# Completion signalling for the K/V scaling stage: separate semaphores for GpSimd's per-pair scaling and the Vector engine's final V scaling, with the matching waits before the score matmuls

A Trainium2 kernel in raw Bass, reviewed for correctness before it was run.

## The reference

~~~python
import numpy as np
import jax
import jax.numpy as jnp
def _softmax(x, axis=-1):
    return jax.nn.softmax(x, axis=axis)
def _gelu(x):
    return jax.nn.gelu(x, approximate=True)
def _silu(x):
    return jax.nn.silu(x)
def _sigmoid(x):
    return jax.nn.sigmoid(x)
def _layernorm(x, axis=-1, eps=1e-5):
    m = jnp.mean(x, axis=axis, keepdims=True)
    v = jnp.var(x, axis=axis, keepdims=True)
    return (x - m) / jnp.sqrt(v + eps)
def _scatter_add(tgt, idx, src, axis=0):
    return tgt.at[idx].add(src)
def _segment_sum(src, seg, n):
    return jax.ops.segment_sum(src, seg, n)
kernel_name = 'mk_conv_preact_d1_conv_nchw256_46dfaa'
def setup_inputs(seed: int = 0):
    np.random.seed(seed)
    _w = jnp.asarray
    def _rec_inputs():
        import jax
        import jax.numpy as jnp
        _gk = jax.random.key(seed)
        x = -0.000125 + 0.9999 * jax.random.normal(jax.random.fold_in(_gk, 1), (8, 256, 128, 128), jnp.float32)
        return x
    x = _rec_inputs()
    def _L0_conv_setup():
        import jax, jax.numpy as jnp
        import numpy as np
        N_FEATS = 256
        N_HEAD = 8
        EPS_LN = 1e-05
        def sine_pos_embed(h, w, num_pos_feats, dtype=jnp.float32):
            eps = 1e-06
            scale = 2.0 * np.pi
            temperature = 10000.0
            y = (jnp.arange(1, h + 1, dtype=dtype) / (h + eps) * scale)[:, None, None]
            x = (jnp.arange(1, w + 1, dtype=dtype) / (w + eps) * scale)[None, :, None]
            dim_t = jnp.arange(num_pos_feats, dtype=dtype)
            dim_t = temperature ** (2.0 * jnp.floor(dim_t / 2.0) / num_pos_feats)
            def interleave(t):
                return jnp.stack((jnp.sin(t[..., 0::2]), jnp.cos(t[..., 1::2])), axis=-1).reshape(t.shape[:-1] + (num_pos_feats,))
            py = jnp.broadcast_to(interleave(y / dim_t), (h, w, num_pos_feats))
            px = jnp.broadcast_to(interleave(x / dim_t), (h, w, num_pos_feats))
            return jnp.concatenate((py, px), axis=-1)
        def _ln(t, g, b, eps=EPS_LN):
            mu = jnp.mean(t, axis=-1, keepdims=True)
            var = jnp.var(t, axis=-1, keepdims=True)
            return (t - mu) * jax.lax.rsqrt(var + eps) * g + b
        key = jax.random.key(seed)
        ks = jax.random.split(key, 4)
        b, c, h, w = (8, N_FEATS, 128, 128)
        d_k = c // N_HEAD
        s = 0.02
        return dict(x=jax.random.normal(ks[0], (b, c, h, w), jnp.float32), Wq=jax.random.normal(ks[1], (c, c), jnp.float32) * s, bq=jnp.zeros((c,), jnp.float32), Wk=jax.random.normal(ks[2], (c, c), jnp.float32) * s, bk=jnp.zeros((c,), jnp.float32), Wv=jax.random.normal(ks[3], (c, c), jnp.float32) * s, bv=jnp.zeros((c,), jnp.float32), gK=jnp.ones((N_HEAD, d_k), jnp.float32), bK=jnp.zeros((N_HEAD, d_k), jnp.float32), gV=jnp.ones((N_HEAD, d_k), jnp.float32), bV=jnp.zeros((N_HEAD, d_k), jnp.float32), g_ln=jnp.ones((c,), jnp.float32), b_ln=jnp.zeros((c,), jnp.float32))
    _L0_conv_all = _L0_conv_setup()
    _L0_conv_in = {k: v for k, v in _L0_conv_all.items() if k in ('Wq', 'bq', 'Wk', 'bk', 'Wv', 'bv', 'gK', 'bK', 'gV', 'bV', 'g_ln', 'b_ln', )}
    del _L0_conv_all
    return {
        "x": x,
        "L0_conv_Wq": _L0_conv_in["Wq"],
        "L0_conv_bq": _L0_conv_in["bq"],
        "L0_conv_Wk": _L0_conv_in["Wk"],
        "L0_conv_bk": _L0_conv_in["bk"],
        "L0_conv_Wv": _L0_conv_in["Wv"],
        "L0_conv_bv": _L0_conv_in["bv"],
        "L0_conv_gK": _L0_conv_in["gK"],
        "L0_conv_bK": _L0_conv_in["bK"],
        "L0_conv_gV": _L0_conv_in["gV"],
        "L0_conv_bV": _L0_conv_in["bV"],
        "L0_conv_g_ln": _L0_conv_in["g_ln"],
        "L0_conv_b_ln": _L0_conv_in["b_ln"],
    }
def reference(x, L0_conv_Wq, L0_conv_bq, L0_conv_Wk, L0_conv_bk, L0_conv_Wv, L0_conv_bv, L0_conv_gK, L0_conv_bK, L0_conv_gV, L0_conv_bV, L0_conv_g_ln, L0_conv_b_ln):
    import jax
    import jax.numpy as jnp
    def _L0_conv_ref(x, Wq, bq, Wk, bk, Wv, bv, gK, bK, gV, bV, g_ln, b_ln):
        import jax, jax.numpy as jnp
        import numpy as np
        N_FEATS = 256
        N_HEAD = 8
        EPS_LN = 1e-05
        def sine_pos_embed(h, w, num_pos_feats, dtype=jnp.float32):
            eps = 1e-06
            scale = 2.0 * np.pi
            temperature = 10000.0
            y = (jnp.arange(1, h + 1, dtype=dtype) / (h + eps) * scale)[:, None, None]
            x = (jnp.arange(1, w + 1, dtype=dtype) / (w + eps) * scale)[None, :, None]
            dim_t = jnp.arange(num_pos_feats, dtype=dtype)
            dim_t = temperature ** (2.0 * jnp.floor(dim_t / 2.0) / num_pos_feats)
            def interleave(t):
                return jnp.stack((jnp.sin(t[..., 0::2]), jnp.cos(t[..., 1::2])), axis=-1).reshape(t.shape[:-1] + (num_pos_feats,))
            py = jnp.broadcast_to(interleave(y / dim_t), (h, w, num_pos_feats))
            px = jnp.broadcast_to(interleave(x / dim_t), (h, w, num_pos_feats))
            return jnp.concatenate((py, px), axis=-1)
        def _ln(t, g, b, eps=EPS_LN):
            mu = jnp.mean(t, axis=-1, keepdims=True)
            var = jnp.var(t, axis=-1, keepdims=True)
            return (t - mu) * jax.lax.rsqrt(var + eps) * g + b
        b, c, h, w = x.shape
        d_k = c // N_HEAD
        n = h * w
        pos = sine_pos_embed(h, w, c // 2, dtype=x.dtype).reshape(1, n, c)
        xs = jnp.transpose(x, (0, 2, 3, 1)).reshape(b, n, c)
        qk_in = xs + pos
        def proj(t, W, bias):
            return (t @ W.T + bias).reshape(b, n, N_HEAD, d_k).transpose(0, 2, 1, 3)
        q = proj(qk_in, Wq, bq)
        k = proj(qk_in, Wk, bk)
        v = proj(xs, Wv, bv)
        k = _ln(k, gK[None, :, None, :], bK[None, :, None, :])
        v = _ln(v, gV[None, :, None, :], bV[None, :, None, :])
        scores = jnp.einsum('bhnd,bhne->bhde', k, v) / n
        out = jnp.einsum('bhnd,bhde->bhne', q, scores)
        out = out.transpose(0, 2, 1, 3).reshape(b, n, c)
        out = out + out
        out = _ln(out, g_ln, b_ln)
        return jnp.transpose(out.reshape(b, h, w, c), (0, 3, 1, 2))
    def _gn(v, G=32, eps=1e-5):
        B_, C_, H_, W_ = v.shape
        g = v.reshape(B_, G, C_ // G, H_, W_)
        m = jnp.mean(g, axis=(2, 3, 4), keepdims=True)
        s = jnp.var(g, axis=(2, 3, 4), keepdims=True)
        return ((g - m) / jnp.sqrt(s + eps)).reshape(v.shape)
    def _ln_c(v, eps=1e-6):
        m = jnp.mean(v, axis=1, keepdims=True)
        s = jnp.var(v, axis=1, keepdims=True)
        return (v - m) / jnp.sqrt(s + eps)
    def _ln_t(v, eps=1e-5):
        m = jnp.mean(v, axis=-1, keepdims=True)
        s = jnp.var(v, axis=-1, keepdims=True)
        return (v - m) / jnp.sqrt(s + eps)
    def _to_tokens(v):
        B_, C_, H_, W_ = v.shape
        return v.reshape(B_, C_, H_ * W_).transpose(0, 2, 1)
    def _from_tokens(t, like):
        B_, C_, H_, W_ = like.shape
        return t.transpose(0, 2, 1).reshape(B_, C_, H_, W_)
    x = x + _L0_conv_ref(_gn(x), L0_conv_Wq, L0_conv_bq, L0_conv_Wk, L0_conv_bk, L0_conv_Wv, L0_conv_bv, L0_conv_gK, L0_conv_bK, L0_conv_gV, L0_conv_bV, L0_conv_g_ln, L0_conv_b_ln)
    return x
_drawn_inputs = setup_inputs
def setup_inputs(seed=0):
    import zlib
    import numpy as np
    out = dict(_drawn_inputs(seed))
    spreads = {'L0_conv_bq': (0.0, 0.1),
     'L0_conv_bk': (0.0, 0.1),
     'L0_conv_bv': (0.0, 0.1),
     'L0_conv_gK': (1.0, 0.2),
     'L0_conv_bK': (0.0, 0.1),
     'L0_conv_gV': (1.0, 0.2),
     'L0_conv_bV': (0.0, 0.1),
     'L0_conv_g_ln': (1.0, 0.2),
     'L0_conv_b_ln': (0.0, 0.1)}
    factors = {}
    for name, (base, spread) in spreads.items():
        noise = np.random.default_rng([zlib.crc32(name.encode()), seed]).standard_normal(out[name].shape)
        drawn = base * np.exp(spread * noise) if base else spread * noise
        out[name] = jnp.asarray(drawn.astype(out[name].dtype))
    for name, factor in factors.items():
        out[name] = (out[name] * factor).astype(out[name].dtype)
    return out
~~~

## The kernel before

This version failed with a semaphore race:

~~~text
SemaphoreRace: DVE (I-1043) increments semaphore 128:k_scaled from 126 to 127 and is not ordered after PE (I-3544)'s wait for it >= 122, which can be met by Pool (I-2860) (incremented it to 121), Pool (I-2861) (incremented it to 122) and also by Pool (I-2860) (incremented it to 121) and this update: on hardware the wait may pass after either.
~~~

Parts that the change does not touch are left out, as marked.

~~~python
from contextlib import ExitStack
import concourse.bass as bass
from concourse import mybir
ALU = mybir.AluOpType
ACT = mybir.ActivationFunctionType
F32 = mybir.dt.float32
F16 = mybir.dt.float16
AX = mybir.AxisListType
P = 128
B = 8
C = 256
CH = C // P
W = 128
ROWS = 128
NPIX = ROWS * W
HEADS = 8
DK = C // HEADS
HPC = HEADS // CH
GTILES = 4
GPIX = GTILES * W
GROUPS = ROWS // GTILES
PAIRS = 2 * GROUPS
SPARE = 4
SLOTS = GROUPS + SPARE
NGROUPS = B * GROUPS
HALF = ROWS // 2
EPS = 1e-5
KVR = 4
VROW = C + 1 + C + 1
WBOUND = 64.0
MBOUND = 32768.0
CONSTS = [("ident", P), ("blk8", P), ("pos", 2 * P), ("lrot", P), ("lone", P), ("mask", P), ("sel", HALF), ("ones", P)]
CAT = {}
# ... lines 34 to 37 left out
NCONST = _at
NKEPT = CAT["pos"][1]
# ... lines 40 to 47 left out
def ends(g):
    return (isinstance(g, int) and g == 0, isinstance(g, int) and g == GROUPS - 1)
def build(nc, x, Wq, bq, Wk, bk, Wv, bv, gK, bK, gV, bV, g_ln, b_ln, consts, y):
    with ExitStack() as ctx:
        def sb(name, shape, dt=F32):
            return ctx.enter_context(nc.sbuf_tensor(name, shape, dt))
        def sem(name):
            return ctx.enter_context(nc.semaphore(name))
# ... lines 56 to 74 left out
        lo = [sb(f"lo{i}", [P, CH, GPIX], F16) for i in range(2)]
        kv = [sb(f"kv{i}", [P, 2, VROW]) for i in range(KVR)]
        sq = [sb(f"sq{i}", [P, 2 * 2 * C]) for i in range(2)]
        ssum = sb("ssum", [P, 4, 2 * 2 * HEADS])
        std = sb("std", [P, 4, 2 * 2 * HEADS])
        rstd = sb("rstd", [P, 4, 2 * 2 * HEADS])
        stats = sb("stats", [P, CH, GROUPS, 6])
        obn = sb("obn", [P, 2, GTILES, 6])
# ... lines 83 to 99 left out
        z = [s[:].rearrange("p (t c) -> p t c", t=GTILES) for s in sq]
        wout = [t[:].rearrange("p a b -> p (a b)")[:, 0:CH * GPIX].rearrange("p (c t) -> p c t", c=CH) for t in kv[0:2]]
        TEMP_SLOT = SLOTS - 12
        flat = xr[:].rearrange("p s c t -> p (s c t)")[:, TEMP_SLOT * CH * GPIX:]
        def temp(i, n):
            return flat[:, i * 1024:i * 1024 + n]
        wk_in = temp(0, 2 * C).rearrange("p (j c) -> p j c", j=CH)
        wv_in = temp(1, 2 * C).rearrange("p (j c) -> p j c", j=CH)
# ... lines 108 to 111 left out
        wc = temp(6, 1024).rearrange("p (c d) -> p c d", c=CH)
        lmat = temp(7, CH * P).rearrange("p (j d) -> p j d", j=CH)
        lone_g = temp(8, CH * P).rearrange("p (j d) -> p j d", j=CH)
        bias_c = temp(9, 2 * C)
        bq_rep = temp(10, CH * P).rearrange("p (j d) -> p j d", j=CH)
        cst_setup = temp(11, NCONST - NKEPT)
        m_cent = sq[0][:, 0:3 * C].rearrange("p (m c) -> p m c", m=3)
        s_gain = sq[1][:, 0:CH * P].rearrange("p (j d) -> p j d", j=CH)
        bias_hi = sq[1][:, CH * P:CH * P + P].bitcast(F16)
        ps = ctx.enter_context(nc.psum_tensor("ps", [P, 8, 512], F32))
        kv_ps = [ps[:, 2 * i:2 * i + 2, :] for i in range(2)]
        o_ps = [ps[:, 2 * i:2 * i + 2, :].rearrange("p a (t c) -> p (a t) c", t=2) for i in range(2)]
        s_ps = [ps[:, 4 + j, 0:P + 1] for j in range(CH)]
        t_ps = [ps[:, 4 + 2 * i:6 + 2 * i, :] for i in range(2)]
        def const(name):
            a, b_ = CAT[name]
            return cst[:, a:b_] if b_ <= NKEPT else cst_setup[:, a - NKEPT:b_ - NKEPT]
        ident = const("ident")
        pos = const("pos").rearrange("p (c t) -> p c t", c=CH)
        params_loaded = sem("params_loaded")
        loaded = [sem(f"loaded{i}") for i in range(4)]
        stored = [sem(f"stored{i}") for i in range(2)]
        setup_dve = sem("setup_dve")
        setup_pe = sem("setup_pe")
        setup_pool = sem("setup_pool")
        max_ready = sem("max_ready")
        wc_ready = sem("wc_ready")
        lmat_ready = sem("lmat_ready")
        ring_free = sem("ring_free")
        stats_done = sem("stats_done")
        gn_dve = sem("gn_dve")
        gn_pe = sem("gn_pe")
        gn_act = sem("gn_act")
        u_ready = sem("u_ready")
        hi_ready = sem("hi_ready")
        lo_ready = sem("lo_ready")
        kv_proj = sem("kv_proj")
        kv_evac = sem("kv_evac")
        squared = sem("squared")
        k_ones = sem("k_ones")
        summed = sem("summed")
        std_ready = sem("std_ready")
        rstd_ready = sem("rstd_ready")
        k_scaled = sem("k_scaled")
        scored = sem("scored")
        sums_done = sem("sums_done")
        kv_free = sem("kv_free")
        mix_dve = sem("mix_dve")
        mix_pe = sem("mix_pe")
        o_ready = sem("o_ready")
        obn_ready = sem("obn_ready")
        ovar_ready = sem("ovar_ready")
        ostd_ready = sem("ostd_ready")
        orstd_ready = sem("orstd_ready")
        z_ready = sem("z_ready")
        t_ready = sem("t_ready")
        w_ready = sem("w_ready")
        y_ready = sem("y_ready")
        x_dram = x.rearrange("b (c p) (k r) w -> b k p c (r w)", p=P, k=GROUPS)
        y_dram = y.rearrange("b (c p) (k r) w -> b k p c (r w)", p=P, k=GROUPS)
        def dram_group(t, n):
            if isinstance(n, int):
                return t[n // GROUPS, n % GROUPS]
            return t[bass.ds(n // GROUPS, 1), bass.ds(n % GROUPS, 1)].rearrange("a k p c t -> p (a k c) t")
        def ring_group(n):
            if isinstance(n, int):
                return xr[:, n % SLOTS]
            return xr[:, bass.ds(n % SLOTS, 1)].rearrange("p a c t -> p (a c) t")
        def wait_parts_free(eng, b, phase, g):
            if phase == 0:
                if not (isinstance(g, int) and g < 2):
                    eng.wait_ge(kv_proj, PAIRS * b + 2 * g - 2)
            elif isinstance(g, int) and g < 2:
                eng.wait_ge(kv_proj, PAIRS * b + PAIRS)
            else:
                eng.wait_ge(o_ready, GROUPS * b + g - 1)
        block = ctx.enter_context(nc.Block())
        @block.sync
        def _(sp):
            def load(n, q):
                if not isinstance(n, int) or n >= 4:
                    sp.wait_ge(loaded[q], (n - q) // 4 * 16)
                sp.dma_start(ring_group(n), dram_group(x_dram, n)).then_inc(loaded[q], 16)
            def store(m, q):
                sp.wait_ge(y_ready, m + 1)
                sp.dma_start(dram_group(y_dram, m), ring_group(m)).then_inc(stored[q % 2], 16)
            def store_and_refill(m, q):
# ... lines 199 to 231 left out
        def _(dve):
# ... lines 233 to 241 left out
            dve.memset(zero16[:], 0.0)
            for t in kv:
                ins = dve.memset(t[:], 1.0)
            ins.then_inc(kv_free, 1)
# ... lines 246 to 248 left out
            link(dve.tensor_copy(wt, ps[:, 0:CH, :]))
            wt_h = wt.rearrange("p c (h d) -> p c h d", d=DK)
            hm = small[:, 0:32].rearrange("p (c h) -> p c h", c=CH)
            link(dve.tensor_reduce(hm, wt_h, AX.X, ALU.add))
            link(dve.tensor_scalar(small[:, 0:32], small[:, 0:32], -1.0 / DK, None, ALU.mult))
            for c in range(CH):
                ins = dve.tensor_tensor(wc[:, c, :].rearrange("p (h d) -> p h d", d=DK), wt_h[:, c],
                                        hm[:, c, :].unsqueeze(2).broadcast_to([P, 16, DK]), ALU.add)
            link(ins)
            bias_h = bias_in.rearrange("p (h d) -> p h d", d=DK)
            link(dve.tensor_reduce(small[:, 0:16], bias_h, AX.X, ALU.add))
            link(dve.tensor_scalar(small[:, 0:16], small[:, 0:16], -1.0 / DK, None, ALU.mult))
            link(dve.tensor_tensor(bias_c.rearrange("p (h d) -> p h d", d=DK), bias_h,
                                   small[:, 0:16].unsqueeze(2).broadcast_to([P, 16, DK]), ALU.add))
            link(dve.memset(small[:], 0.0))
            def absmax(col, src):
                return dve.tensor_reduce(small[:, col:col + 1], src, AX.XY, ALU.max, apply_absolute_value=True)
            absmax(0, wc)
            absmax(1, wq_in)
# ... lines 268 to 274 left out
            link(dve.tensor_scalar(small[:, 8:16], max_all[:], 1e-12, None, ALU.max))
            link(dve.scalar_tensor_tensor(small[:, 16:17], small[:, 10:11], float(DK) ** 0.5, small[:, 11:12], ALU.mult, ALU.add))
            link(dve.scalar_tensor_tensor(small[:, 17:18], small[:, 12:13], float(DK) ** 0.5, small[:, 13:14], ALU.mult, ALU.add))
            link(dve.tensor_scalar(small[:, 16:18], small[:, 16:18], 1e-3, None, ALU.max))
            link(dve.tensor_tensor(small[:, 18:19], small[:, 16:17], small[:, 17:18], ALU.mult))
            link(dve.tensor_tensor(small[:, 19:20], small[:, 18:19], small[:, 9:10], ALU.mult))
            link(dve.reciprocal(small[:, 20:21], small[:, 8:9]))
            link(dve.reciprocal(small[:, 21:22], small[:, 19:20]))
            link(dve.tensor_scalar(small[:, 22:23], small[:, 20:21], WBOUND, None, ALU.mult))
            link(dve.tensor_scalar(small[:, 23:24], small[:, 21:22], MBOUND / (2 * DK), None, ALU.mult))
            link(dve.tensor_scalar(small[:, 24:25], small[:, 23:24], 1.0 / NPIX, None, ALU.mult))
            link(dve.tensor_scalar(eps[:, 1:2], small[:, 22:23], small[:, 22:23], EPS, ALU.mult, ALU.mult))
            link(dve.tensor_scalar(eps[:, 2:3], small[:, 23:24], small[:, 23:24], EPS / 4, ALU.mult, ALU.mult))
            link(dve.tensor_scalar(wc, wc, small[:, 22:23], None, ALU.mult))
            link(dve.tensor_scalar(bias_c, bias_c, small[:, 22:23], None, ALU.mult))
            dve.tensor_copy(wkv_hi[:], wc).then_inc(wc_ready, 1)
            dve.wait_ge(wc_ready, 1)
            link(dve.tensor_tensor(wkv_lo[:], wc, wkv_hi[:], ALU.subtract))
            for j in range(CH):
                ins = dve.tensor_scalar(lone_g[:, j, :], const("lone"), cols[:, 1, j:j + 1], None, ALU.mult)
            link(ins)
            for j in range(CH):
                dve.scalar_tensor_tensor(lmat[:, j, :], const("lrot"), cols[:, 0, j:j + 1], lone_g[:, j, :], ALU.mult, ALU.add)
            for j in range(CH):
                dve.tensor_copy(bq_rep[:, j, :], cols[:, 2, j:j + 1].broadcast_to([P, P]))
                for t, o in ((gvm, 0), (bvm, C)):
                    ins = dve.tensor_tensor(t[:, j, :], gv_in[:, o + j * P:o + (j + 1) * P], const("mask"), ALU.mult)
            ins.then_inc(lmat_ready, 1)
            dve.wait_ge(setup_pe, 2)
# ... lines 304 to 311 left out
            for j in range(CH):
                dve.tensor_scalar(wql[:, j, :], ps[:, 5 + j, 0:C], small[:, 24:25], None, ALU.mult)
                ins = dve.tensor_scalar(bql[:, j, :], ps[:, 5 + j, C:C + P], small[:, 24:25], None, ALU.mult)
            link(ins)
            dve.drain().then_inc(ring_free, 1)
            def group_stats(b, g, q, chunks=range(CH)):
                n = GROUPS * b + g
                dve.wait_ge(loaded[q], (n - q) // 4 * 16 + 16)
                for c in chunks:
                    if isinstance(g, int):
                        dst = stats[:, c, g, :]
                    else:
                        dst = stats[:, c, bass.ds(g, 1), :].rearrange("p a s -> p (a s)")
                    dve.bn_stats(dst, ring_group(n)[:, c, :]).then_inc(stats_done, 1)
            def group_norm(b):
                G = 8
# ... lines 328 to 336 left out
                dve.wait_ge(gn_dve, G * b + 3)
                dve.tensor_tensor(gsq[:], gdev[:], gdev[:], ALU.mult).then_inc(gn_dve, 1)
                dve.wait_ge(gn_dve, G * b + 4)
                dve.tensor_tensor(gvar[:], gsq[:], mv[:, :, 1], ALU.add).then_inc(gn_dve, 1)
# ... lines 341 to 343 left out
            def group_shift(b):
                G = 8
                dve.scalar_tensor_tensor(gshift[:], gmean[:], -1.0, grstd[:], ALU.mult, ALU.mult).then_inc(gn_dve, 1)
                dve.wait_ge(kv_free, b + 1)
                dve.wait_ge(gn_dve, G * b + 7)
# ... lines 349 to 352 left out
            def normalise(b, g, par):
                H = 2 * GROUPS * b + g
                if not (isinstance(g, int) and g < 2):
                    dve.wait_ge(hi_ready, H - 1)
                xg = ring_group(GROUPS * b + g)
                for c in range(CH):
                    ins = dve.tensor_scalar(u[par][:, c, :], xg[:, c, :], gmean[:, c:c + 1], grstd[:, c:c + 1],
                                            ALU.subtract, ALU.mult)
                ins.then_inc(u_ready, 1)
            def low_part(b, g, par):
                H = 2 * GROUPS * b + g
# ... lines 364 to 366 left out
            def evacuate(b, p, q):
                Pn = PAIRS * b + p
                dve.wait_ge(kv_proj, Pn + 1)
                if not (isinstance(p, int) and p < KVR):
                    dve.wait_ge(scored, Pn - KVR + 1)
                dst = kv[q][:].rearrange("p t (a c) -> p t a c", a=2)[:, :, :, 0:C]
                src = kv_ps[q % 2].rearrange("p t (a c) -> p t a c", a=2)
                add = kv_add[:].rearrange("p (a c) -> p a c", a=2).unsqueeze(1).broadcast_to([P, 2, 2, C])
                dve.tensor_tensor(dst, src, add, ALU.add).then_inc(kv_evac, 1)
            def sum_squares(b, p, q):
                Pn = PAIRS * b + p
                dve.wait_ge(squared, Pn + 1)
                dve.tensor_reduce(ssum[:, q, :], sq[q % 2][:].rearrange("p (h d) -> p h d", d=DK),
                                  AX.X, ALU.add).then_inc(summed, 1)
            def inverse_std(b, p, q):
                Pn = PAIRS * b + p
                dve.wait_ge(std_ready, Pn + 1)
                dve.reciprocal(rstd[:, q, :], std[:, q, :]).then_inc(rstd_ready, 1)
            def phase1_group(b, g, par):
                p, q = 2 * g, 2 * par
                first, last = ends(g)
                if last:
                    evacuate(b, p, q)
                    inverse_std(b, p - 2, (q + 2) % 4)
                    sum_squares(b, p - 1, (q + 3) % 4)
                    inverse_std(b, p - 1, (q + 3) % 4)
                    sum_squares(b, p, q)
                    inverse_std(b, p, q)
                    evacuate(b, p + 1, q + 1)
                    sum_squares(b, p + 1, q + 1)
                    inverse_std(b, p + 1, q + 1)
                    scale_v(b, p + 1, q + 1)
                    return
                normalise(b, g + 1, 1 - par)
                evacuate(b, p, q)
                if not first:
                    inverse_std(b, p - 2, (q + 2) % 4)
                low_part(b, g + 1, 1 - par)
                if not first:
                    sum_squares(b, p - 1, (q + 3) % 4)
                evacuate(b, p + 1, q + 1)
                if not first:
                    inverse_std(b, p - 1, (q + 3) % 4)
                sum_squares(b, p, q)
            def scale_v(b, p, q):
                dve.wait_ge(rstd_ready, PAIRS * b + p + 1)
                v = kv[q][:, :, C + 1:2 * C + 1].rearrange("p t (h d) -> p t h d", d=DK)
                r = rstd[:, q, :].rearrange("p (t a h) -> p t a h", t=2, a=2)
                dve.tensor_tensor(v, v, r[:, :, 1, :].unsqueeze(3).broadcast_to([P, 2, HEADS, DK]), ALU.mult
                                  ).then_inc(k_scaled, 1)
            def mix(b, meanwhile):
                N = 6
                dve.wait_ge(sums_done, b + 1)
                for j in range(CH):
                    v0, one = (1, 0) if j == 0 else (0, P)
                    dve.tensor_tensor(s_gain[:, j, :], s_ps[j][:, v0:v0 + P], gvm[:, j, :], ALU.mult)
                    ins = dve.tensor_copy(mmean[:, j:j + 1], s_ps[j][:, one:one + 1])
                ins.then_inc(mix_dve, 1)
                dve.wait_ge(mix_dve, N * b + 1)
                for j in range(CH):
                    ins = dve.scalar_tensor_tensor(sprime[:, j, :], bvm[:, j, :], mmean[:, j:j + 1], s_gain[:, j, :],
                                                   ALU.mult, ALU.add)
                ins.then_inc(mix_dve, 1)
                meanwhile()
                dve.wait_ge(mix_pe, b + 1)
                m_ps = ps[:, 0:3, 0:C]
                dve.tensor_reduce(mmean[:, 0:3], m_ps, AX.X, ALU.add).then_inc(mix_dve, 1)
                dve.wait_ge(mix_dve, N * b + 3)
                for i in range(3):
                    ins = dve.scalar_tensor_tensor(m_cent[:, i, :], mmean[:, i:i + 1].broadcast_to([P, C]), -1.0 / C,
                                                   m_ps[:, i, :], ALU.mult, ALU.add)
                ins.then_inc(mix_dve, 1)
                dve.wait_ge(mix_dve, N * b + 4)
                dve.tensor_copy(m_hi[:, 0:2, :], m_cent[:, 0:2, :])
                dve.tensor_copy(m_hi[0:1, 2, :], m_cent[0:1, 2, :])
                dve.tensor_copy(bias_hi[32:33, :],
                                m_cent[32:33, 2, :]).then_inc(mix_dve, 1)
                dve.wait_ge(mix_dve, N * b + 5)
                dve.tensor_tensor(m_lo[:], m_cent[:, 0:2, :], m_hi[:, 0:2, :], ALU.subtract)
                dve.tensor_tensor(m_hi[32:33, 2, :], m_cent[32:33, 2, :],
                                  bias_hi[32:33, :],
                                  ALU.subtract).then_inc(mix_dve, 1)
                dve.wait_ge(mix_dve, N * b + 6)
            def with_positions(b, g, par):
                H = 2 * GROUPS * b + GROUPS + g
                dve.wait_ge(lo_ready, H - 1)
                xg = ring_group(GROUPS * b + g)
                row = bass.ds(g * GTILES, GTILES)
                add0 = posb[:, 0, row].unsqueeze(2).broadcast_to([P, GTILES, W])
                add1 = posb[:, 1, :].unsqueeze(1).broadcast_to([P, GTILES, W])
                for c, add in ((0, add0), (1, add1)):
                    ins = dve.scalar_tensor_tensor(u[par][:, c, :].rearrange("p (r w) -> p r w", w=W),
                                                   xg[:, c, :].rearrange("p (r w) -> p r w", w=W),
                                                   grstd[:, c:c + 1], add, ALU.mult, ALU.add)
                ins.then_inc(u_ready, 1)
            def out_stats(b, g, par, between):
# ... lines 463 to 476 left out
            def phase2_four(b, it, more, first=False, last=False):
                for h in range(4):
                    g = 4 * it + h
                    stat = more and not (first and h < 2)
                    if not (last and h >= 2):
                        with_positions(b, g + 2, h % 2)
                    if stat:
# ... lines 484 to 510 left out
        def _(act):
            def high_part(b, phase, g, par):
                H = 2 * GROUPS * b + GROUPS * phase + g
# ... lines 514 to 516 left out
            def square(b, p, q):
                Pn = PAIRS * b + p
                act.wait_ge(kv_evac, Pn + 1)
                if not (isinstance(p, int) and p < 2):
                    act.wait_ge(summed, Pn - 1)
                act.activation(sq[q % 2][:].rearrange("p (a c) -> p a c", c=C),
                               kv[q][:].rearrange("p t (a c) -> p (t a) c", a=2)[:, :, 0:C],
                               ACT.Square).then_inc(squared, 1)
            def ones_in_k(b, p, q):
                Pn = PAIRS * b + p
                act.wait_ge(squared, Pn + 1)
                k31 = kv[q][:, :, 0:C].rearrange("p t (h d) -> p t h d", d=DK)[:, :, :, DK - 1]
                act.copy(k31, eps[:, 3:4].unsqueeze(1).broadcast_to([P, 2, HEADS])).then_inc(k_ones, 1)
            def kv_std(b, p, q):
                Pn = PAIRS * b + p
                act.wait_ge(summed, Pn + 1)
                act.activation(std[:, q, :], ssum[:, q, :], ACT.Sqrt, bias=eps[:, 1:2], scale=1.0 / DK).then_inc(std_ready, 1)
            def phase1_group(b, g, par):
                p, q = 2 * g, 2 * par
                first, last = ends(g)
                if not last:
                    high_part(b, 0, g + 1, 1 - par)
                square(b, p, q)
                if not first:
                    kv_std(b, p - 1, (q + 3) % 4)
                ones_in_k(b, p, q)
                if last:
                    kv_std(b, p, q)
                square(b, p + 1, q + 1)
                if not last:
                    kv_std(b, p, q)
                ones_in_k(b, p + 1, q + 1)
            def normalise_out(b, g, par):
                Gn = GROUPS * b + g
                act.wait_ge(ovar_ready, Gn + 1)
                act.activation(ostd[:, par, :], omv[:, par, :, 1], ACT.Sqrt, bias=eps[:, 2:3]).then_inc(ostd_ready, 1)
                act.wait_ge(orstd_ready, Gn + 1)
                if not (isinstance(g, int) and g < 2):
                    act.wait_ge(t_ready, Gn - 1)
                for t in range(GTILES):
                    ins = act.activation(z[par][:, t, :], o_ps[par][:, t, :], ACT.Copy, scale=orstd[:, par, t:t + 1])
                ins.then_inc(z_ready, 1)
            def gain_bias(b, g, par):
                Gn = GROUPS * b + g
                act.wait_ge(t_ready, Gn + 1)
                if not (isinstance(g, int) and g < 2):
                    act.wait_ge(y_ready, Gn - 1)
                for c in range(CH):
                    ins = act.activation(wout[par][:, c, :], t_ps[par][:, c, :], ACT.Identity,
                                         bias=cols[:, 4, c:c + 1], scale=cols[:, 3, c:c + 1])
                ins.then_inc(w_ready, 1)
            def phase2_group(b, g, par):
                if not (isinstance(g, int) and g >= GROUPS - 2):
                    high_part(b, 1, g + 2, par)
                if not (isinstance(g, int) and g < 2):
                    gain_bias(b, g - 2, par)
                normalise_out(b, g, par)
            with act.Fori(0, B) as b:
                act.wait_ge(gn_pe, 2 * b + 2)
                act.activation(gstd[:], ps[:, 0, 2:2 + CH], ACT.Sqrt, bias=eps[:, 0:1]).then_inc(gn_act, 1)
                high_part(b, 0, 0, 0)
                sweep(act, phase1_group, b)
                kv_std(b, PAIRS - 1, 3)
                high_part(b, 1, 0, 0)
                high_part(b, 1, 1, 1)
                sweep(act, phase2_group, b, head=4)
                gain_bias(b, GROUPS - 2, 0)
                gain_bias(b, GROUPS - 1, 1)
        @block.gpsimd
        def _(pool):
            pool.wait_ge(max_ready, 1)
            pool.partition_all_reduce(max_all[:], max_in[:], P, bass.bass_isa.ReduceOp.max).then_inc(setup_pool, 1)
            def scale_pair(b, p, q):
                Pn = PAIRS * b + p
                pool.wait_ge(rstd_ready, Pn + 1)
                r = rstd[:, q, :].rearrange("p (t a h) -> p t a h", t=2, a=2)
                k = kv[q][:, :, 0:C].rearrange("p t (h d) -> p t h d", d=DK)[:, :, :, 0:DK - 1]
                pool.tensor_tensor(k, k, r[:, :, 0, :].unsqueeze(3).broadcast_to([P, 2, HEADS, DK - 1]), ALU.mult
                                   ).then_inc(k_scaled, 1)
                if isinstance(p, int) and p == PAIRS - 1:
                    return
                v = kv[q][:, :, C + 1:2 * C + 1].rearrange("p t (h d) -> p t h d", d=DK)
                pool.tensor_tensor(v, v, r[:, :, 1, :].unsqueeze(3).broadcast_to([P, 2, HEADS, DK]), ALU.mult
                                   ).then_inc(k_scaled, 1)
            def low_part(b, g, par):
                H = 2 * GROUPS * b + GROUPS + g
                pool.wait_ge(hi_ready, H + 1)
                wait_parts_free(pool, b, 1, g)
                pool.tensor_tensor(lo[par][:], u[par][:], hi[par][:], ALU.subtract).then_inc(lo_ready, 1)
            def residual(b, g, par):
                Gn = GROUPS * b + g
                pool.wait_ge(w_ready, Gn + 1)
                xg = ring_group(GROUPS * b + g)
                pool.tensor_tensor(xg, xg, wout[par], ALU.add).then_inc(y_ready, 1)
            def phase2_group(b, g, par):
                if not (isinstance(g, int) and g >= GROUPS - 2):
                    low_part(b, g + 2, par)
                if not (isinstance(g, int) and g < 2):
                    residual(b, g - 2, par)
            def ones_beside_v():
                one = eps[:, 3:4].unsqueeze(1).broadcast_to([P, 4, 1])
                for i in range(2):
                    ins = pool.tensor_tensor(kv[i][:].rearrange("p t (a c) -> p (t a) c", a=2)[:, :, C:C + 1],
                                             one, one, ALU.mult)
                ins.then_inc(kv_free, 1)
            with pool.Fori(0, B) as b:
                for q in range(4):
                    scale_pair(b, q, q)
                with pool.Fori(1, PAIRS // 4 - 1) as i:
                    for q in range(4):
                        scale_pair(b, 4 * i + q, q)
                for q in range(4):
                    scale_pair(b, PAIRS - 4 + q, q)
                low_part(b, 0, 0)
                low_part(b, 1, 1)
                sweep(pool, phase2_group, b)
                residual(b, GROUPS - 2, 0)
                residual(b, GROUPS - 1, 1)
                pool.wait_ge(y_ready, GROUPS * b + GROUPS)
                ones_beside_v()
        @block.tensor
        def _(pe):
            pe.wait_ge(params_loaded, 16 * 14)
            for c in range(CH):
                for i, w in enumerate((wk_in, wv_in)):
                    for j in range(CH):
                        mm = pe.transpose(ps[:, c, i * C + j * P:i * C + (j + 1) * P], w[:, j, c * P:(c + 1) * P], ident)
            mm.then_inc(setup_pe, 1)
            pe.wait_ge(wc_ready, 1)
            pe.matmul(ps[:, 2, 0:C], pos[:, 1, :], wc[:, 1, 0:C], start=True, stop=True)
            for h in range(2):
                for d in range(2):
                    mm = pe.matmul(ps[d * HALF:(d + 1) * HALF, 3 + h, 0:C], pos[:, 0, h * HALF:(h + 1) * HALF],
                                   wc[:, 0, 0:C], start=True, stop=True)
            mm.then_inc(setup_pe, 1)
            pe.wait_ge(lmat_ready, 1)
            for j in range(CH):
                pe.matmul(ps[:, 5 + j, 0:C], lmat[:, j, :], wq_in[:, j, :], start=True, stop=True)
                mm = pe.matmul(ps[:, 5 + j, C:C + P], lmat[:, j, :], bq_rep[:, j, :], start=True, stop=True)
            mm.then_inc(setup_pe, 1)
            def project(b, g, t, par, out):
                px = slice(t * W, (t + 1) * W)
                row = g * GTILES + t
                if isinstance(g, int):
                    s = sel[:, row % HALF:row % HALF + 1]
                    r = rowpart[:, row // HALF, :]
                else:
                    s = sel[:, bass.ds(row % HALF, 1)]
                    r = rowpart[:, bass.ds(row // HALF, 1), :].rearrange("p a c -> p (a c)")
                pe.matmul(out, hi[par][:, 0, px], wkv_hi[:, 0, :], start=True, stop=False)
                pe.matmul(out, hi[par][:, 0, px], wkv_lo[:, 0, :], start=False, stop=False)
                pe.matmul(out[:, 0:C], s.broadcast_to([P, P]), r, start=False, stop=False, skip_group_check=True)
                pe.matmul(out, lo[par][:, 0, px], wkv_hi[:, 0, :], start=False, stop=False)
                pe.matmul(out, hi[par][:, 1, px], wkv_hi[:, 1, :], start=False, stop=False)
                pe.matmul(out, hi[par][:, 1, px], wkv_lo[:, 1, :], start=False, stop=False)
                return pe.matmul(out, lo[par][:, 1, px], wkv_hi[:, 1, :], start=False, stop=True)
            def project_pair(b, g, h, par):
                Pn = PAIRS * b + 2 * g + h
                H = 2 * GROUPS * b + g
                if h == 0:
                    pe.wait_ge(lo_ready, H + 1)
                if not (isinstance(g, int) and g == 0):
                    pe.wait_ge(kv_evac, Pn - 1)
                for t in range(2):
                    mm = project(b, g, 2 * h + t, par, kv_ps[h][:, t, :])
                mm.then_inc(kv_proj, 1)
            def scores(b, p, q):
                Pn = PAIRS * b + p
                pe.wait_ge(k_scaled, 2 * Pn + 2)
                pe.wait_ge(k_ones, Pn + 1)
                for t in range(2):
                    for j in range(CH):
                        v0 = C + j * (P + 1)
                        mm = pe.matmul(s_ps[j], kv[q][:, t, j * P:(j + 1) * P], kv[q][:, t, v0:v0 + P + 1],
                                       start=False, stop=False, skip_group_check=True)
                mm.then_inc(scored, 1)
            def phase1_group(b, g, par):
                q = 2 * par
                score = not (isinstance(g, int) and g < 2)
                if score:
                    scores(b, 2 * g - 4, q)
                project_pair(b, g, 0, par)
                if score:
                    scores(b, 2 * g - 3, q + 1)
                project_pair(b, g, 1, par)
                if isinstance(g, int) and g == 1:
                    pe.wait_ge(kv_free, b + 1)
                    for j in range(CH):
                        pe.matmul(s_ps[j], zero16[:, 0:P], zero16[:], start=True, stop=False, skip_group_check=True)
            def project_out(b, g, par):
                H = 2 * GROUPS * b + GROUPS + g
                Gn = GROUPS * b + g
                pe.wait_ge(lo_ready, H + 1)
                if not (isinstance(g, int) and g < 2):
                    pe.wait_ge(z_ready, Gn - 1)
                for t in range(GTILES):
                    px = slice(t * W, (t + 1) * W)
                    out = o_ps[par][:, t, :]
                    first = True
                    for c in range(CH):
                        for st, m in ((hi, m_hi), (hi, m_lo), (lo, m_hi)):
                            pe.matmul(out, st[par][:, c, px], m[:, c, :], start=first, stop=False)
                            first = False
                    mm = pe.matmul(out, ones_hl[:], m_hi[:, 2, :], start=False, stop=True)
                mm.then_inc(o_ready, 1)
                return mm
            def transpose_back(b, g, par):
                Gn = GROUPS * b + g
                pe.wait_ge(z_ready, Gn + 1)
                if not (isinstance(g, int) and g < 2):
                    pe.wait_ge(w_ready, Gn - 1)
                for t in range(GTILES):
# ... lines 729 to 731 left out
            def phase2_group(b, g, par):
                project_out(b, g, par)
                if not (isinstance(g, int) and g < 2):
                    transpose_back(b, g - 2, par)
            with pe.Fori(0, B) as b:
# ... lines 737 to 740 left out
                sweep(pe, phase1_group, b)
                for p in range(PAIRS - 4, PAIRS):
                    scores(b, p, p % 4)
                for j in range(CH):
# ... lines 745 to 756 left out
def _constants():
# ... lines 758 to 762 left out
    put("ident", np.eye(P, dtype=f))
    same = np.kron(np.eye(P // DK, dtype=f), np.ones((DK, DK), f))
    put("mask", same)
    put("blk8", np.kron(np.eye(P // 8, dtype=f), np.full((8, 8), 0.125, f)))
    rot = np.eye(DK, dtype=f)
    rot[DK - 1, :] = -1
    rot[:, DK - 1] = 0
    one = np.zeros((DK, DK), f)
    one[:, DK - 1] = 1
    put("lrot", np.kron(np.eye(P // DK, dtype=f), rot))
    put("lone", np.kron(np.eye(P // DK, dtype=f), one))
    half = C // 2
    t = (np.arange(1, W + 1, dtype=f) / f(W + 1e-6) * f(2.0 * np.pi)).astype(f)
# ... lines 776 to 782 left out
    put("ones", np.repeat(((p == 0) | (p == 32)).astype(f)[:, None], P, axis=1))
    return out
_INS = ["x", "L0_conv_Wq", "L0_conv_bq", "L0_conv_Wk", "L0_conv_bk", "L0_conv_Wv", "L0_conv_bv", "L0_conv_gK",
        "L0_conv_bK", "L0_conv_gV", "L0_conv_bV", "L0_conv_g_ln", "L0_conv_b_ln"]
def kernel(**inputs):
# ... lines 788 to 793 left out
    for name in _INS:
        a = _np.ascontiguousarray(inputs[name])
        arrays[f"in_{name}_dram"] = a
        args.append(nc.dram_tensor(f"in_{name}_dram", a.shape, _mybir.dt.from_np(a.dtype), kind="ExternalInput").ap())
    arrays["consts_dram"] = _constants()
    args.append(nc.dram_tensor("consts_dram", (P, NCONST), _mybir.dt.float32, kind="ExternalInput").ap())
    args.append(nc.dram_tensor("out_0_dram", (B, C, ROWS, W), _mybir.dt.float32, kind="ExternalOutput").ap())
    build(nc, *args)
    r = _run(nc, [arrays], core_ids=[0])
    return r.results[0]["out_0_dram"]
~~~

## The change

The scaling of K and V by the inverse standard deviation runs on GpSimd, except that the V half of each image's last pair runs on the Vector engine to shorten the tail of phase 1. The change gives each engine its own semaphore. `scaled` rises once per pair from GpSimd, and `last_v_scaled` rises once per image from the Vector engine. The score matmuls wait for `Pn + 1` on the first and, only for the last pair, for `b + 1` on the second, so each wait names one set of increments.

~~~diff
--- before.py
+++ after.py
@@ -151,9 +151,10 @@
         k_ones = sem("k_ones")
         summed = sem("summed")
         std_ready = sem("std_ready")
         rstd_ready = sem("rstd_ready")
-        k_scaled = sem("k_scaled")
+        scaled = sem("scaled")
+        last_v_scaled = sem("last_v_scaled")
         scored = sem("scored")
         sums_done = sem("sums_done")
         kv_free = sem("kv_free")
         mix_dve = sem("mix_dve")
@@ -412,9 +413,9 @@
                 dve.wait_ge(rstd_ready, PAIRS * b + p + 1)
                 v = kv[q][:, :, C + 1:2 * C + 1].rearrange("p t (h d) -> p t h d", d=DK)
                 r = rstd[:, q, :].rearrange("p (t a h) -> p t a h", t=2, a=2)
                 dve.tensor_tensor(v, v, r[:, :, 1, :].unsqueeze(3).broadcast_to([P, 2, HEADS, DK]), ALU.mult
-                                  ).then_inc(k_scaled, 1)
+                                  ).then_inc(last_v_scaled, 1)
             def mix(b, meanwhile):
                 N = 6
                 dve.wait_ge(sums_done, b + 1)
                 for j in range(CH):
@@ -590,15 +591,13 @@
                 Pn = PAIRS * b + p
                 pool.wait_ge(rstd_ready, Pn + 1)
                 r = rstd[:, q, :].rearrange("p (t a h) -> p t a h", t=2, a=2)
                 k = kv[q][:, :, 0:C].rearrange("p t (h d) -> p t h d", d=DK)[:, :, :, 0:DK - 1]
-                pool.tensor_tensor(k, k, r[:, :, 0, :].unsqueeze(3).broadcast_to([P, 2, HEADS, DK - 1]), ALU.mult
-                                   ).then_inc(k_scaled, 1)
-                if isinstance(p, int) and p == PAIRS - 1:
-                    return
-                v = kv[q][:, :, C + 1:2 * C + 1].rearrange("p t (h d) -> p t h d", d=DK)
-                pool.tensor_tensor(v, v, r[:, :, 1, :].unsqueeze(3).broadcast_to([P, 2, HEADS, DK]), ALU.mult
-                                   ).then_inc(k_scaled, 1)
+                ins = pool.tensor_tensor(k, k, r[:, :, 0, :].unsqueeze(3).broadcast_to([P, 2, HEADS, DK - 1]), ALU.mult)
+                if not (isinstance(p, int) and p == PAIRS - 1):
+                    v = kv[q][:, :, C + 1:2 * C + 1].rearrange("p t (h d) -> p t h d", d=DK)
+                    ins = pool.tensor_tensor(v, v, r[:, :, 1, :].unsqueeze(3).broadcast_to([P, 2, HEADS, DK]), ALU.mult)
+                ins.then_inc(scaled, 1)
             def low_part(b, g, par):
                 H = 2 * GROUPS * b + GROUPS + g
                 pool.wait_ge(hi_ready, H + 1)
                 wait_parts_free(pool, b, 1, g)
@@ -681,9 +680,11 @@
                     mm = project(b, g, 2 * h + t, par, kv_ps[h][:, t, :])
                 mm.then_inc(kv_proj, 1)
             def scores(b, p, q):
                 Pn = PAIRS * b + p
-                pe.wait_ge(k_scaled, 2 * Pn + 2)
+                pe.wait_ge(scaled, Pn + 1)
+                if isinstance(p, int) and p == PAIRS - 1:
+                    pe.wait_ge(last_v_scaled, b + 1)
                 pe.wait_ge(k_ones, Pn + 1)
                 for t in range(2):
                     for j in range(CH):
                         v0 = C + j * (P + 1)
~~~

## The check

The check is the build for the chip, then a run in the instruction-level simulator with its race detector on. The run must end, and the outputs must be finite and agree with the reference within bounds. The ways it can end:

A. it passes
B. a data race: two accesses to the same memory (SBUF, PSUM or DRAM) that nothing orders, a PSUM bank conflict among them
C. a semaphore race: a wait that different increments can meet, or an increment or clear that is not ordered with a wait and can change what the wait sees
D. deadlock or hang: instructions wait on each other for ever, whether the build finds the cycle, the simulator stops, or the run times out
E. NaN or inf turns up in an output or on the way
F. wrong values: finite, but they differ from the reference by more than the check allows
G. a read of memory that was never written or still holds another tile's data, or an access out of bounds
H. the build refuses the kernel: no space, an operand or instruction that the hardware rules do not allow, or a check of the builder such as low-precision accumulation
I. the chip stops the program with an error

## The review, before the run

**The earlier fault.** `k_scaled` was raised by two engines. The Vector engine's increment for pair 63 could stand in for a GpSimd increment that the pair-60 wait (`>= 122`) was meant to see. Now `scaled` is raised only in `scale_pair` on GpSimd and `last_v_scaled` only in `scale_v` on the Vector engine. Each semaphore has one incrementing engine in program order, so no foreign increment can meet a wait early.

**Counts for `scaled`.** GpSimd covers pairs 0..3, then `Fori(1, PAIRS // 4 - 1)` with i = 1..14 covers 4..59, then 60..63. That is 64 increments per image, one per pair. PE waits `scaled >= 64b + p + 1`, and pair 63 of image b brings it to exactly 64(b+1). PE consumes pairs up to 2·31−3 = 59 in the sweep and 60..63 in the tail.

**Counts for `last_v_scaled`.** There is one increment per image, in the `last` branch of the Vector engine's `phase1_group`: p = 62, so `scale_v(b, 63, 3)`. PE waits `b + 1` under `isinstance(p, int) and p == PAIRS - 1`. The tail `for p in range(PAIRS - 4, PAIRS)` uses Python integers, so that test fires. GpSimd's last four pairs are integers too, so V is skipped there exactly once. The next image's increment comes after `sums_done`, so it follows PE's previous wait.

**K write without its own increment.** For pairs other than 63, only the V instruction carries `then_inc(scaled, 1)`. Each Q7 core works through its queue in order, and completion needs all eight cores. V's completion therefore implies K's. `ones_beside_v` and many Vector loops signal the same way.

**Pair 63 shared by two engines.** GpSimd writes inside K columns 0..255 of each `t` row while the Vector engine writes V columns 257..512. The row is 514 wide, so the strided regions interleave but share no byte. Both only read `rstd[:, 3, :]`. This concurrency deserves the least trust, because it needs the detector to follow exact elements.

**ACT's K column.** `ones_in_k(p)` precedes `kv_std(p)` in ACT order. It is therefore ordered before `rstd_ready` and both scalings.

**Reuse of `kv` and `rstd`.** `evacuate(p)` waits `scored >= Pn - 3`, so PE has finished pair p−4. PE waited for both scalings of that pair, hence GpSimd's `rstd` reads are finished too. Across images, `mix` waits `sums_done`, which follows the scores of pair 63. Slots 0 and 1, reused as `wout`, are released through `kv_free`.

**Vector read after write.** `scale_v` waits `rstd_ready >= 64b + 64`. Its chain runs back through `std_ready`, `summed` and `squared` to the evacuation of the same slot.

**Deadlock.** Vector order at g = 31 is evacuate 62, finish 60 to 62, evacuate 63, sum, invert, scale. `evacuate(63)` needs `scored >= 60`, and PE reaches pair 59 after GpSimd's pair 59, whose `rstd` came at g = 30. PE's projection of pair 63 needs `kv_evac >= 62`, already given. ACT does `kv_std(63)` after the sweep. No cycle appears, and the new waits ask for nothing later than the old ones.

**Other semaphores raised by two engines.** On `lo_ready`, GpSimd's phase-2 increments follow `kv_proj >= 64b + 64`, which is after all 32 Vector increments and PE's waits on them. The next image's Vector increments follow `o_ready` for all groups. On `kv_free`, GpSimd's increment for image b follows PE's wait through `t_ready`, `w_ready` and `y_ready`.

**PSUM.** `s_ps` (banks 4 and 5) is zeroed after `kv_free` and read by `mix` after `sums_done`. It is next overwritten by transposes that depend on Vector work after `mix`.

**Numerics.** Every K and V element that was scaled is still multiplied once, so values do not change.

**Remaining doubt.** The failed run stopped at the end of image 0's phase 1, so it gives no evidence about phase 2 or later images. Some lines there are not shown.

Chances: A 0.77, B 0.06, C 0.05, D 0.03, E 0.01, F 0.04, G 0.01, H 0.02, I 0.01.

Forecast: A

## The result

The version passed the check.

## Why

**What the earlier run decides.** The tool message names one semaphore: the Vector engine's increment of `k_scaled` "from 126 to 127" is not ordered after PE's wait for `>= 122`. The old wait was `pe.wait_ge(k_scaled, 2 * Pn + 2)`, so 122 in image 0 is pair 60. GpSimd's increments to 121 and 122 are that pair's K and V.

The Vector increment comes from `scale_v` on pair 63. It waits for `rstd_ready`, which the Vector engine raises itself. Its last tie to the scores is `evacuate(63)`, which waits `scored >= 60`, meaning pairs 0 to 59 are done. Nothing there waits for GpSimd's pair 60. On another timing, K of pair 60 (121) plus the Vector increment makes 122 while V of pair 60 is still unscaled.

**Why the split closes it.** `scaled` is raised only by `ins.then_inc(scaled, 1)` on GpSimd, and `last_v_scaled` only in `scale_v`. A value on either now names a definite prefix of one engine's work. The change touches only this signalling, and the version passes, so the evidence joins the failure to the shared counter.

**The counts.** GpSimd runs pairs 0 to 3, then 14 trips of four (4 to 59), then 60 to 63: 64 increments per image. PE waits `scaled >= Pn + 1`, and pair 63 of image b needs 64(b+1), the exact total. `last_v_scaled` rises once per image against `b + 1`.

Keeping `2 * Pn + 2` with one increment per pair would have hung (not run). PE's wait before pair 3 would need 8, which GpSimd reaches only with pair 7. On the Vector engine, `evacuate(7)` comes before the `inverse_std(7)` that GpSimd needs, and it waits `scored >= 4`. PE gives that increment only after pair 3's scores.

**One increment for two instructions.** For every pair but 63, K carries no increment and V, issued after it on GpSimd, does. The Trainium skill, "GPSIMD Engine Reference", says that a core takes the next instruction after its share of the last, and that completion needs all eight cores. From these two rules it is inferred that V's completion covers K. Putting the increment on K would have left PE's read of V unordered (not run).

**The last pair.** Two engines may write `kv[3]` at once: GpSimd inside columns 0 to 255, the Vector engine columns 257 to 512 of each 514-wide row. No byte is shared, and PE takes both waits before reading. The test `isinstance(p, int) and p == PAIRS - 1` is true on PE because the tail is `for p in range(PAIRS - 4, PAIRS)`, a Python loop. In a runtime loop it would be false, the second wait would vanish, and PE could read V while it is being scaled (not run).

**What is not settled.** The printed failure belongs to image 0's phase 1, so it shows nothing about the rest; only the pass covers phase 2 and later images. Some lines are left out, among them the code that raises `sums_done`. No run drops one of the new waits, so the need for each rests on the code.

## On a chip

The pass shows one simulated timing with its race detector; no chip run is shown. The step that relies most on the chip is that V's completion on GpSimd also covers K's writes, which is inferred from the in-order start and the completion rule in the Trainium skill, "GPSIMD Engine Reference". By the Trainium skill, "SBUF — State Buffer", a Vector instruction with two SBUF inputs contends with a GpSimd instruction that reads SBUF, so the two scalings of pair 63 may take turns on the chip, which costs time and leaves the order of the waits intact.

## The review in hindsight

The forecast was right. The deciding step was to read the earlier message as a fault of a shared counter and then check that "Each semaphore has one incrementing engine in program order". Counting 64 increments per image against `Pn + 1`, and one against `b + 1`, closed the other danger of such a change, a wait that can never be met.

It also tested the two places the new code leans on: the K instruction without its own increment, and the integer test that puts the second wait on PE's last pair. Both were closed by a line or by the engine's completion rule.

The place it trusted least, two engines writing `kv[3]` at once, was safe. It had already shown the columns to be disjoint, so the doubt there was about the detector's precision. The walk through `lo_ready` and `kv_free`, which are also raised by two engines, was worth the space: they have the same shape as the old fault, and what separates them is a chain of waits between the two engines' increments.

## What to carry to other kernels

When two engines raise one semaphore, ask for every wait whether the other engine's increment can arrive before the one the wait means. If no wait orders the two, give each engine its own semaphore and let the consumer wait on both. After such a split, recount every wait over every loop trip, because the old multiples no longer fit. Where one increment now covers two instructions, check that they run in order on one engine, that the increment sits on the later one, and that the later one's completion also covers the earlier one's writes, which two DMAs on one queue do not always give.
